# Start-up of the decoder-layer kernel: order of the constant loads on the sync queue, placement of the vector engine's initial zeroing, and an early Exp on the scalar engine

A Trainium2 kernel in raw Bass, reviewed for correctness before it was run.

## The reference

~~~python
import numpy as np
import jax
import jax.numpy as jnp
def _softmax(x, axis=-1):
    return jax.nn.softmax(x, axis=axis)
def _gelu(x):
    return jax.nn.gelu(x, approximate=True)
def _silu(x):
    return jax.nn.silu(x)
def _sigmoid(x):
    return jax.nn.sigmoid(x)
def _layernorm(x, axis=-1, eps=1e-05):
    m = jnp.mean(x, axis=axis, keepdims=True)
    v = jnp.var(x, axis=axis, keepdims=True)
    return (x - m) / jnp.sqrt(v + eps)
def _scatter_add(tgt, idx, src, axis=0):
    return tgt.at[idx].add(src)
def _segment_sum(src, seg, n):
    return jax.ops.segment_sum(src, seg, n)
kernel_name = 'mk_decoder_postln_d1_seqx_r8_b22e7a'
def setup_inputs(seed: int=0):
    np.random.seed(seed)
    _w = jnp.asarray
    def _rec_inputs():
        import jax
        import jax.numpy as jnp
        _rk = jax.random.key(seed)
        x = -0.0002928 + 1 * jax.random.normal(jax.random.fold_in(_rk, 1), (8, 256, 128), jnp.float32)
        _lenS = 256 - jax.random.randint(jax.random.fold_in(_rk, 7), (8,), 0, max(1, 256 // 4) + 1, jnp.int32)
        _lenS2 = 64 - jax.random.randint(jax.random.fold_in(_rk, 8), (8,), 0, max(1, 64 // 4) + 1, jnp.int32)
        _ctx_1024P = jax.random.normal(jax.random.fold_in(_rk, 11), (8, 16, 128), jnp.float32)
        _ctx_1024c = jax.random.dirichlet(jax.random.fold_in(_rk, 511), 0.3 * jnp.ones((16,), jnp.float32), (8, 64))
        _ctx_1024t = jnp.einsum('bsk,bkd->bsd', _ctx_1024c, _ctx_1024P)
        _ctx_1024t = _ctx_1024t * jax.lax.rsqrt(jnp.mean(jnp.square(_ctx_1024t)) + 1e-12) * 0.953939
        ctx_1024 = -1.39393e-06 + 0.999914 * (_ctx_1024t + 0.3 * jax.random.normal(jax.random.fold_in(_rk, 611), (8, 64, 128), jnp.float32))
        _validS = jnp.arange(256)[None, :] < _lenS[:, None]
        _validS2 = jnp.arange(64)[None, :] < _lenS2[:, None]
        _causal = jnp.tril(jnp.ones((256, 256), dtype=bool))
        mask_1x1xSxS2_fk1 = jnp.where(jnp.broadcast_to(_validS2[0:1, None, None, :], (1, 1, 256, 64)), 1.0, 0.0).astype(jnp.float32)
        return (x, ctx_1024, mask_1x1xSxS2_fk1)
    x, ctx_1024, mask_1x1xSxS2_fk1 = _rec_inputs()
    def _L0_attn_setup():
        import jax, jax.numpy as jnp
        import numpy as np
        B, S, D = (2, 256, 128)
        H = 16
        HD = D // H
        def _rope_tables(seq_len, head_dim, dtype):
            pos = jnp.arange(seq_len, dtype=dtype)
            inv = jnp.power(10000.0, -2.0 * jnp.arange(head_dim // 2, dtype=dtype) / head_dim)
            ang = pos[:, None] * inv[None, :]
            cos_pos = jnp.repeat(jnp.cos(ang), 2, axis=-1)
            sin_pos = jnp.repeat(jnp.sin(ang), 2, axis=-1)
            return (cos_pos, sin_pos)
        def _rotate_half_interleaved(x):
            x2 = jnp.stack([-x[..., 1::2], x[..., 0::2]], axis=-1)
            return x2.reshape(x.shape)
        key = jax.random.key(seed)
        ks = jax.random.split(key, 4)
        scale = 1.0 / np.sqrt(D)
        return {'hidden_states': jax.random.normal(ks[0], (B, S, D), jnp.float32), 'Wq': jax.random.normal(ks[1], (D, D), jnp.float32) * scale, 'bq': jnp.zeros((D,), jnp.float32), 'Wk': jax.random.normal(ks[2], (D, D), jnp.float32) * scale, 'bk': jnp.zeros((D,), jnp.float32), 'Wv': jax.random.normal(ks[3], (D, D), jnp.float32) * scale, 'bv': jnp.zeros((D,), jnp.float32)}
    _L0_attn_all = _L0_attn_setup()
    _L0_attn_in = {k: v for k, v in _L0_attn_all.items() if k in ('Wq', 'bq', 'Wk', 'bk', 'Wv', 'bv')}
    del _L0_attn_all
    def _L0_xattn_setup():
        import jax, jax.numpy as jnp
        import numpy as np
        B, S, D, H = (2, 256, 128, 16)
        DEPTH = D // H
        def _split_heads(x):
            b, s, _ = x.shape
            return x.reshape(b, s, H, DEPTH).transpose(0, 2, 1, 3)
        key = jax.random.key(seed)
        ks = jax.random.split(key, 12)
        scale = 1.0 / np.sqrt(D)
        inp = {'query': jax.random.normal(ks[0], (B, S, D), jnp.float32), 'key_': jax.random.normal(ks[1], (B, S, D), jnp.float32), 'value': jax.random.normal(ks[2], (B, S, D), jnp.float32), 'mask': jnp.triu(jnp.ones((S, S), jnp.float32), k=1)[None, None], 'wq_w': jax.random.normal(ks[3], (D, D), jnp.float32) * scale, 'wq_b': jnp.zeros((D,), jnp.float32), 'wk_w': jax.random.normal(ks[4], (D, D), jnp.float32) * scale, 'wk_b': jnp.zeros((D,), jnp.float32), 'wv_w': jax.random.normal(ks[5], (D, D), jnp.float32) * scale, 'wv_b': jnp.zeros((D,), jnp.float32), 'dense_w': jax.random.normal(ks[6], (D, D), jnp.float32) * scale, 'dense_b': jnp.zeros((D,), jnp.float32)}
        return inp
    _L0_xattn_all = _L0_xattn_setup()
    _L0_xattn_in = {k: v for k, v in _L0_xattn_all.items() if k in ('wq_w', 'wq_b', 'wk_w', 'wk_b', 'wv_w', 'wv_b', 'dense_w', 'dense_b')}
    del _L0_xattn_all
    def _L0_ffn_setup():
        import jax, jax.numpy as jnp
        import numpy as np
        HIDDEN = 128
        INTER = 512
        key = jax.random.key(seed)
        k1, k2, k3, k4, k5 = jax.random.split(key, 5)
        hidden_states = jax.random.normal(k1, (4, 256, HIDDEN), dtype=jnp.float32)
        W1 = jax.random.normal(k2, (HIDDEN, INTER), dtype=jnp.float32) * (1.0 / np.sqrt(HIDDEN))
        b1 = jax.random.normal(k3, (INTER,), dtype=jnp.float32) * 0.02
        W2 = jax.random.normal(k4, (INTER, HIDDEN), dtype=jnp.float32) * (1.0 / np.sqrt(INTER))
        b2 = jax.random.normal(k5, (HIDDEN,), dtype=jnp.float32) * 0.02
        return {'hidden_states': hidden_states, 'W1': W1, 'b1': b1, 'W2': W2, 'b2': b2}
    _L0_ffn_all = _L0_ffn_setup()
    _L0_ffn_in = {k: v for k, v in _L0_ffn_all.items() if k in ('W1', 'b1', 'W2', 'b2')}
    del _L0_ffn_all
    return {'x': x, 'ctx_1024': ctx_1024, 'mask_1x1xSxS2_fk1': mask_1x1xSxS2_fk1, 'L0_attn_Wq': _L0_attn_in['Wq'], 'L0_attn_bq': _L0_attn_in['bq'], 'L0_attn_Wk': _L0_attn_in['Wk'], 'L0_attn_bk': _L0_attn_in['bk'], 'L0_attn_Wv': _L0_attn_in['Wv'], 'L0_attn_bv': _L0_attn_in['bv'], 'L0_xattn_wq_w': _L0_xattn_in['wq_w'], 'L0_xattn_wq_b': _L0_xattn_in['wq_b'], 'L0_xattn_wk_w': _L0_xattn_in['wk_w'], 'L0_xattn_wk_b': _L0_xattn_in['wk_b'], 'L0_xattn_wv_w': _L0_xattn_in['wv_w'], 'L0_xattn_wv_b': _L0_xattn_in['wv_b'], 'L0_xattn_dense_w': _L0_xattn_in['dense_w'], 'L0_xattn_dense_b': _L0_xattn_in['dense_b'], 'L0_ffn_W1': _L0_ffn_in['W1'], 'L0_ffn_b1': _L0_ffn_in['b1'], 'L0_ffn_W2': _L0_ffn_in['W2'], 'L0_ffn_b2': _L0_ffn_in['b2']}
def reference(x, ctx_1024, mask_1x1xSxS2_fk1, L0_attn_Wq, L0_attn_bq, L0_attn_Wk, L0_attn_bk, L0_attn_Wv, L0_attn_bv, L0_xattn_wq_w, L0_xattn_wq_b, L0_xattn_wk_w, L0_xattn_wk_b, L0_xattn_wv_w, L0_xattn_wv_b, L0_xattn_dense_w, L0_xattn_dense_b, L0_ffn_W1, L0_ffn_b1, L0_ffn_W2, L0_ffn_b2):
    import jax
    import jax.numpy as jnp
    def _L0_attn_ref(hidden_states, Wq, bq, Wk, bk, Wv, bv):
        import jax, jax.numpy as jnp
        import numpy as np
        B, S, D = (2, 256, 128)
        H = 16
        HD = D // H
        def _rope_tables(seq_len, head_dim, dtype):
            pos = jnp.arange(seq_len, dtype=dtype)
            inv = jnp.power(10000.0, -2.0 * jnp.arange(head_dim // 2, dtype=dtype) / head_dim)
            ang = pos[:, None] * inv[None, :]
            cos_pos = jnp.repeat(jnp.cos(ang), 2, axis=-1)
            sin_pos = jnp.repeat(jnp.sin(ang), 2, axis=-1)
            return (cos_pos, sin_pos)
        def _rotate_half_interleaved(x):
            x2 = jnp.stack([-x[..., 1::2], x[..., 0::2]], axis=-1)
            return x2.reshape(x.shape)
        b, s, d = hidden_states.shape
        q = hidden_states @ Wq + bq
        k = hidden_states @ Wk + bk
        v = hidden_states @ Wv + bv
        q = q.reshape(b, s, H, HD).transpose(0, 2, 1, 3)
        k = k.reshape(b, s, H, HD).transpose(0, 2, 1, 3)
        v = v.reshape(b, s, H, HD).transpose(0, 2, 1, 3)
        cos_pos, sin_pos = _rope_tables(s, HD, hidden_states.dtype)
        q = q * cos_pos + _rotate_half_interleaved(q) * sin_pos
        k = k * cos_pos + _rotate_half_interleaved(k) * sin_pos
        scores = jnp.einsum('bhqd,bhkd->bhqk', q, k) / jnp.sqrt(jnp.asarray(HD, hidden_states.dtype))
        probs = jax.nn.softmax(scores, axis=-1)
        ctx = jnp.einsum('bhqk,bhkd->bhqd', probs, v)
        ctx = ctx.transpose(0, 2, 1, 3).reshape(b, s, d)
        return ctx
    def _L0_xattn_ref(query, key_, value, mask, wq_w, wq_b, wk_w, wk_b, wv_w, wv_b, dense_w, dense_b):
        import jax, jax.numpy as jnp
        import numpy as np
        B, S, D, H = (2, 256, 128, 16)
        DEPTH = D // H
        def _split_heads(x):
            b, s, _ = x.shape
            return x.reshape(b, s, H, DEPTH).transpose(0, 2, 1, 3)
        q = _split_heads(query @ wq_w.T + wq_b)
        k = _split_heads(key_ @ wk_w.T + wk_b)
        v = _split_heads(value @ wv_w.T + wv_b)
        logits = jnp.einsum('bhqd,bhkd->bhqk', q, k) / jnp.sqrt(jnp.float32(DEPTH))
        logits = logits + mask * -1000000000.0
        attn = jax.nn.softmax(logits, axis=-1)
        out = jnp.einsum('bhqk,bhkd->bhqd', attn, v)
        out = out.transpose(0, 2, 1, 3).reshape(query.shape[0], -1, D)
        return out @ dense_w.T + dense_b
    def _L0_ffn_ref(hidden_states, W1, b1, W2, b2):
        import jax, jax.numpy as jnp
        import numpy as np
        HIDDEN = 128
        INTER = 512
        h = jax.nn.relu(jnp.einsum('bsh,hi->bsi', hidden_states, W1) + b1)
        return jnp.einsum('bsi,ih->bsh', h, W2) + b2
    x = _layernorm(x + _L0_attn_ref(x, L0_attn_Wq, L0_attn_bq, L0_attn_Wk, L0_attn_bk, L0_attn_Wv, L0_attn_bv), axis=-1)
    x = _layernorm(x + _L0_xattn_ref(x, ctx_1024, ctx_1024, mask_1x1xSxS2_fk1, L0_xattn_wq_w, L0_xattn_wq_b, L0_xattn_wk_w, L0_xattn_wk_b, L0_xattn_wv_w, L0_xattn_wv_b, L0_xattn_dense_w, L0_xattn_dense_b), axis=-1)
    x = _layernorm(x + _L0_ffn_ref(x, L0_ffn_W1, L0_ffn_b1, L0_ffn_W2, L0_ffn_b2), axis=-1)
    return x
_drawn_inputs = setup_inputs
def setup_inputs(seed=0):
    import zlib
    import numpy as np
    out = dict(_drawn_inputs(seed))
    spreads = {'L0_attn_bq': (0.0, 0.8),
     'L0_attn_bk': (0.0, 0.8),
     'L0_attn_bv': (0.0, 0.1),
     'L0_xattn_wq_b': (0.0, 0.339),
     'L0_xattn_wk_b': (0.0, 0.8),
     'L0_xattn_wv_b': (0.0, 0.1),
     'L0_xattn_dense_b': (0.0, 0.1)}
    factors = {'L0_ffn_b1': 5.121, 'L0_ffn_b2': 3.43}
    for name, (base, spread) in spreads.items():
        noise = np.random.default_rng([zlib.crc32(name.encode()), seed]).standard_normal(out[name].shape)
        drawn = base * np.exp(spread * noise) if base else spread * noise
        out[name] = jnp.asarray(drawn.astype(out[name].dtype))
    for name, factor in factors.items():
        out[name] = (out[name] * factor).astype(out[name].dtype)
    return out
~~~

## The kernel before

This version passed the check below.

Parts that the change does not touch are left out, as marked.

~~~python
from contextlib import ExitStack
import concourse.bass as bass
from concourse import mybir
F32 = mybir.dt.float32
F32R = mybir.dt.float32r
ALU = mybir.AluOpType
ACT = mybir.ActivationFunctionType
AX = mybir.AxisListType
P = 128
B, S, D = 8, 256, 128
SC = 64
H, HD = 16, 8
FF = 512
QT = S // P
QUADS, HQ = 4, 4
PAIRS = H // 2
FC = FF // P
STRIP = 32
CELL = 16
QROWS = HQ * HD
NROWS = 3 * QROWS
MROWS = 2 * HQ
EPS = 1e-5
MASK_SCALE = -1e9
KSCALE = HD ** -0.5
FIRST = [("ident", P), ("wq", D), ("wk", D), ("bq", 1), ("bk", 1), ("head_of_row", HQ)]
SECOND = [("cos", 2 * S), ("sin", 2 * S), ("wv", D), ("bv", D)]
LATER = [("wqx", D), ("wkx", D), ("wvx", D), ("dense", D), ("w1", FF), ("w2", FC * D), ("bqx", 1), ("bkx", 1),
# ... lines 29 to 35 left out
FIRST_AT, FIRST_N = columns(FIRST)
SECOND_AT, SECOND_N = columns(SECOND)
LATER_AT, LATER_N = columns(LATER)
def real(b):
    return 0 <= b < B
SPACES = ("q0", "q1", "k", "b0", "b1")
USES = (
# ... lines 43 to 51 left out
ONCE = ("vxb", "kxp", "vxa")
FIRST_E, LAST_E = -2, 13
SPACE_OF = {use: space for use, _, space in USES}
# ... lines 55 to 63 left out
TURN = turns()
def build(nc, x_d, xT_d, ctxT_d, first_d, second_d, later_d, out_d):
    with ExitStack() as ctx:
        def sb(name, shape):
            return ctx.enter_context(nc.sbuf_tensor(name, shape, F32))
        def psum(name, shape):
            return ctx.enter_context(nc.psum_tensor(name, shape, F32))
        def sem(name):
            return ctx.enter_context(nc.semaphore(name))
        def sems(name, n):
            return [sem(f"{name}{j}") for j in range(n)]
        z_self = [nc.dram_tensor(f"z_self{b}", [8, P, S], F32, kind="Internal").ap() for b in range(2)]
        z_qx = nc.dram_tensor("z_qx", [3, P, S], F32, kind="Internal").ap()
        z_kx = nc.dram_tensor("z_kx", [3, P, B, SC], F32, kind="Internal").ap()
        first = sb("first_sb", [P, FIRST_N])
        second = sb("second_sb", [P, SECOND_N])
        later = sb("later_sb", [P, LATER_N])
        def const(name):
            for array, at in ((first, FIRST_AT), (second, SECOND_AT), (later, LATER_AT)):
                if name in at:
                    return array[:, at[name][0]:at[name][0] + at[name][1]]
            raise KeyError(name)
        xT = sb("xT_sb", [P, 2, S])
        x_res = sb("x_res", [P, QT, D])
        ctxT = sb("ctxT_sb", [P, B, 2, SC])
        qk = sb("qk", [P, 2, S])
        qk_swapped = sb("qk_swapped", [P, 2, S])
        qk_cos = sb("qk_cos", [P, 2, S])
        qk_sin = sb("qk_sin", [P, 2, S])
        qk_rope = sb("qk_rope", [P, 2, S])
        qk_parts = sb("qk_parts", [P, 4, S])
        q_rows = sb("q_rows", [P, 2, QUADS, S])
        k_diag = sb("k_diag", [P, 2, HQ, QUADS, S])
        v_ones = sb("v_ones", [P, 2, QT, H, 3 * CELL])
        neg_max = sb("neg_max", [P, QUADS, QT, HQ])
        max_parts = sb("max_parts", [P, QUADS, QT, P // QT])
        probs = sb("probs", [P, QUADS, HQ, QT, S])
        ctxvT = sb("ctxvT", [P, 2, S])
        recip1 = sb("recip1", [P, QT * H])
        att1 = sb("att1", [P, QT, D])
        sum1 = sb("sum1", [P, QT, D])
        x1 = sb("x1", [P, QT, D])
        x1_bias = sb("x1_bias", [P, QT, D])
        x1T = sb("x1T", [P, S])
        qx = sb("qx", [P, S])
        qx_parts = sb("qx_parts", [P, 2, S])
        qx_slots = sb("qx_slots", [P, QUADS, S])
        kx = sb("kx", [P, B, SC])
        kx_parts = sb("kx_parts", [P, 2, B, SC])
        kx_diag = sb("kx_diag", [P, 2, QUADS, HQ, SC])
        vx_ones = sb("vx_ones", [P, B, PAIRS, STRIP])
        neg_maxx = sb("neg_maxx", [P, QT * QUADS, HQ])
        maxx_parts = sb("maxx_parts", [P, QT * QUADS, STRIP])
        probsx = sb("probsx", [P, PAIRS, S])
        attvT = sb("attvT", [P, 2, S])
        recip2 = sb("recip2", [P, QT * H])
        att2 = sb("att2", [P, QT, D])
        att2T = sb("att2T", [P, S])
        sum2 = sb("sum2", [P, QT, D])
        x2 = sb("x2", [P, QT, D])
        x2_bias = sb("x2_bias", [P, QT, D])
        x2T = sb("x2T", [P, S])
        hT = sb("hT", [P, FC, S])
        sum3 = sb("sum3", [P, QT, D])
        y = sb("y", [P, QT, D])
        stats = sb("stats", [P, 3, QT, 6])
        mean_var = sb("mean_var", [P, 3, QT, 2])
        rstd = sb("rstd", [P, 3, QT])
        minus_half = sb("minus_half", [P, QT])
        var_eps = sb("var_eps", [P, 3, QT])
        mask_neg = sb("mask_neg", [P, S])
        mask_parts = sb("mask_parts", [P, S])
        mask_hi = sb("mask_hi", [P, S])
        key_of_row = sb("key_of_row", [P, 8 * SC])
        scores_qk = psum("scores_qk", [P, 2, 1024])
        scores_kq = psum("scores_kq", [P, 1024])
        bank = psum("bank", [P, 2, 512])
        written = {space: sem(f"written_{space}") for space in SPACES}
        read = {space: sem(f"read_{space}") for space in SPACES}
        def made(use, b):
            space, before = TURN[use, b]
            return written[space], before + 1
        def taken(use, b):
            space, before = TURN[use, b]
            return read[space], before + 1
        def earlier(use, b):
            space, before = TURN[use, b]
            return read[space], before
        def misc(use):
            return bank[:, SPACES.index(SPACE_OF[use]) - 3, :]
        def by_query(use):
            return scores_qk[:, SPACES.index(SPACE_OF[use]), :]
        first_in, second_in, later_in, ctxT_in = sem("first_in"), sem("second_in"), sem("later_in"), sem("ctxT_in")
        diag_zeroed, rows_zeroed, parts_zeroed = sems("diag_zeroed", 2), sem("rows_zeroed"), sem("parts_zeroed")
        ones_cleared, ones_placed, kx_cleared = sem("ones_cleared"), sem("ones_placed"), sem("kx_cleared")
        mask_step, consts_ready = sem("mask_step"), sem("consts_ready")
        xT_in, xres_in = sems("xT_in", 2), sem("xres_in")
        qk_swap_in = sem("qk_swap_in")
        rope_cos, rope_sin, rope_done = sem("rope_cos"), sem("rope_sin"), sem("rope_done")
        qk_hi_done, qk_lo_done = sem("qk_hi_done"), sem("qk_lo_done")
        z_hi_out, z_lo_out, q_in, k_in = sem("z_hi_out"), sem("z_lo_out"), sems("q_in", 2), sems("k_in", 2)
        diag_ready, kx_heads_in = sems("diag_ready", 2), sem("kx_heads_in")
        max_hi_done, max_split = sems("max_hi_done", QUADS), sems("max_split", QUADS)
        recip1_done, sum1_done = sem("recip1_done"), sem("sum1_done")
        stats_done, aggr_done, var_done, rstd_done = (sems(n, 3) for n in ("stats_done", "aggr_done", "var_done", "rstd_done"))
        x1_done, x1b_done, qx_hi_done, qx_lo_done = sem("x1_done"), sem("x1b_done"), sem("qx_hi_done"), sem("qx_lo_done")
        qx_out, qx_in = sem("qx_out"), sem("qx_in")
        kx_hi_done, kx_lo_done, kx_out, kx_in = sem("kx_hi_done"), sem("kx_lo_done"), sem("kx_out"), sems("kx_in", 2)
        maxx_hi_done, maxx_split = sem("maxx_hi_done"), sem("maxx_split")
        recip2_done, x2_done, x2b_done, y_done, stored = sem("recip2_done"), sem("x2_done"), sem("x2b_done"), sem("y_done"), sem("stored")
        def rope_cosine(eng, ops, b):
            eng.wait_ge(*taken("qkp", b))
            if b:
                eng.wait_ge(rope_done, b)
            ops.tensor_tensor(qk_cos[:], qk[:], const("cos").rearrange("p (j c) -> p j c", j=2), ALU.mult
                              ).then_inc(rope_cos, 1)
        def rope_sine(eng, ops, b):
            eng.wait_ge(qk_swap_in, 32 * (b + 1))
            ops.tensor_tensor(qk_sin[:], qk_swapped[:], const("sin").rearrange("p (j c) -> p j c", j=2), ALU.mult
                              ).then_inc(rope_sin, 1)
        def rope_sum(eng, ops, b):
            eng.wait_ge(rope_cos, b + 1)
            eng.wait_ge(rope_sin, b + 1)
            if b:
                eng.wait_ge(qk_lo_done, b)
            ops.tensor_tensor(qk_rope[:], qk_cos[:], qk_sin[:], ALU.add).then_inc(rope_done, 1)
        def qk_low(eng, ops, b):
            eng.wait_ge(qk_hi_done, b + 1)
            if b:
                eng.wait_ge(z_lo_out, 16 * b)
            ops.tensor_tensor(qk_parts[:, 1:4:2, :].bitcast(F32R), qk_rope[:], qk_parts[:, 0:4:2, :],
                              ALU.subtract).then_inc(qk_lo_done, 1)
        block = ctx.enter_context(nc.Block())
        @block.sync
        def _(sp):
            def load_first():
                sp.dma_start(first[:], first_d).then_inc(first_in, 16)
            def load_second():
                sp.dma_start(second[:], second_d).then_inc(second_in, 16)
            def load_later():
                sp.dma_start(later[:], later_d).then_inc(later_in, 16)
            def load_ctxT():
                sp.dma_start(ctxT[:], ctxT_d).then_inc(ctxT_in, 16)
            def load_xT(b):
                if b > 1:
                    sp.wait_ge(*made("v", b - 2))
                sp.dma_start(xT[:, b % 2, :], xT_d[b]).then_inc(xT_in[b % 2], 16)
# ... lines 211 to 234 left out
                    for g in range(QUADS):
                        sp.wait_ge(*made(f"E{g}1", b - 2))
                        sp.wait_ge(*made(f"E{g}0", b - 2))
            def load_q(b):
                rows_free(b)
                q_image = z_self[b % 2][0:3].rearrange("s (r g) c -> (s r) g c", g=QUADS)
                sp.dma_start(q_rows[0:NROWS, b % 2, :, :], q_image).then_inc(q_in[b % 2], 16)
            def load_k(b):
                rows_free(b)
                k_image = z_self[b % 2][3:6].rearrange("s (r h g) c -> (s r) h g c", h=HQ, g=QUADS)
                if b < 2:
                    sp.wait_ge(diag_zeroed[b], 1)
                for h in range(HQ):
                    sp.dma_start(k_diag[h:NROWS:HQ, b % 2, h, :, :], k_image[:, h, :, :]).then_inc(k_in[b % 2], 16)
            def load_x(b):
                if b:
                    sp.wait_ge(sum1_done, b)
                sp.dma_start(x_res[:], x_d[b].rearrange("(t p) d -> p t d", p=P)).then_inc(xres_in, 16)
            def kx_image():
                z = z_kx.rearrange("s p b c -> p s (b c)")
                sp.wait_ge(kx_hi_done, 1)
                sp.dma_start(z[:, 1:3, :], kx_parts[:, 0:1, :, :].rearrange("p o b c -> p o (b c)").to_broadcast([P, 2, B * SC])
                             ).then_inc(kx_out, 16)
                sp.wait_ge(kx_lo_done, 1)
                sp.dma_start(z[:, 0, :], kx_parts[:, 1, :, :].rearrange("p b c -> p (b c)")).then_inc(kx_out, 16)
            def load_kx(b):
                k_image = z_kx[:, :, b, :].rearrange("s (r h g) c -> (s r) h g c", h=HQ, g=QUADS)
                sp.wait_ge(kx_out, 32)
                sp.wait_ge(kx_cleared, 1)
                if b > 1:
                    sp.wait_ge(*made("Y0", b - 2))
                    sp.wait_ge(*made("Y1", b - 2))
                for h in range(HQ):
                    sp.dma_start(kx_diag[h:NROWS:HQ, b % 2, :, h, :], k_image[:, h, :, :]).then_inc(kx_in[b % 2], 16)
            def qx_image_high(b):
                if b:
                    sp.wait_ge(qx_in, 16 * b)
                sp.wait_ge(qx_hi_done, b + 1)
                sp.dma_start(z_qx.rearrange("s p c -> p s c")[:, 0:2, :], qx_parts[:, 0:1, :].to_broadcast([P, 2, S])
                             ).then_inc(qx_out, 16)
            def qx_image_low(b):
                if b:
                    sp.wait_ge(qx_in, 16 * b)
                sp.wait_ge(qx_lo_done, b + 1)
                sp.dma_start(z_qx[2], qx_parts[:, 1, :]).then_inc(qx_out, 16)
            def load_qx(b):
                sp.wait_ge(qx_out, 32 * (b + 1))
                if b:
                    sp.wait_ge(*made("Y0", b - 1))
                    sp.wait_ge(*made("Y1", b - 1))
                sp.dma_start(qx_slots[0:NROWS, :, :], z_qx.rearrange("s (r g) c -> (s r) g c", g=QUADS)).then_inc(qx_in, 16)
            def store(b):
                sp.wait_ge(y_done, b + 1)
                sp.dma_start(out_d[b].rearrange("(t p) d -> p t d", p=P), y[:]).then_inc(stored, 16)
            for e in range(-56, 14):
                if e == -36:
                    load_first()
                if real(e + 2):
                    swap(e + 2)
                if real(e - 2):
                    load_kx(e - 2)
                if e == -56:
                    load_later()
                if real(e - 1):
                    load_x(e - 1)
                if real(e - 2):
                    qx_image_high(e - 2)
                    qx_image_low(e - 2)
                    load_qx(e - 2)
                if real(e - 6):
                    store(e - 6)
                if real(e + 1):
                    load_q(e + 1)
                if e == -29:
                    load_ctxT()
                if real(e + 1):
                    load_k(e + 1)
                if real(e + 3):
                    load_xT(e + 3)
                if e == 0:
                    kx_image()
                if real(e + 2):
                    images_high(e + 2)
                if e == -3:
                    load_second()
                if real(e + 2):
                    images_low(e + 2)
            sp.wait_ge(stored, 16 * (B + 1))
        @block.tensor
        def _(pe):
            ident = const("ident")
            qr_r, kd_r = q_rows[:].bitcast(F32R), k_diag[:].bitcast(F32R)
            qxs_r, kxd_r = qx_slots[:].bitcast(F32R), kx_diag[:].bitcast(F32R)
            mask_r, keys_r = mask_parts[:].bitcast(F32R), key_of_row[:].bitcast(F32R)
            def written_by(mm, use):
                mm.then_inc(written[SPACE_OF[use]], 1)
            def qk_proj(b):
                pe.wait_ge(xT_in[b % 2], 16 * (b // 2 + 1))
                if TURN["qkp", b][1]:
                    pe.wait_ge(*earlier("qkp", b))
                o = misc("qkp")
                pe.matmul(o[:, 0:S], const("wq"), xT[:, b % 2, :], start=True, stop=True)
                mm = pe.matmul(o[:, S:2 * S], const("wk"), xT[:, b % 2, :], start=True, stop=True)
                written_by(mm, "qkp")
            def v_proj(b):
                pe.wait_ge(xT_in[b % 2], 16 * (b // 2 + 1))
                pe.wait_ge(second_in, 16)
                if TURN["v", b][1]:
                    pe.wait_ge(*earlier("v", b))
                for t in range(QT):
                    mm = pe.matmul(misc("v")[:, t * P:(t + 1) * P], xT[:, b % 2, t * P:(t + 1) * P], const("wv"),
                                   start=True, stop=True)
                written_by(mm, "v")
            def max_scores(b, g, t):
                use = f"M{g}{t}"
                pe.wait_ge(q_in[b % 2], 16 * (b // 2 + 1))
                pe.wait_ge(k_in[b % 2], 64 * (b // 2 + 1))
                if TURN[use, b][1]:
                    pe.wait_ge(*earlier(use, b))
                for h in range(0, HQ, 2):
                    mm = pe.matmul(by_query(use)[:, h * S:(h + 2) * S], qr_r[0:NROWS, b % 2, g, t * P:(t + 1) * P],
                                   kd_r[0:NROWS, b % 2, h:h + 2, g, :], start=True, stop=True)
                written_by(mm, use)
            def max_transposes(b, g):
                pe.wait_ge(max_split[g], b + 1)
                if TURN[f"mT{g}", b][1]:
                    pe.wait_ge(*earlier(f"mT{g}", b))
                mm = pe.transpose(misc(f"mT{g}")[:, 0:P], max_parts[:, g, :, :], ident)
                written_by(mm, f"mT{g}")
            def exp_scores(b, g, half):
                use = f"E{g}{half}"
                pe.wait_ge(*taken(f"mT{g}", b))
                if b < 2:
                    pe.wait_ge(diag_ready[b], 1)
                if TURN[use, b][1]:
                    pe.wait_ge(*earlier(use, b))
                for j in range(2):
                    for kt in range(QT):
                        mm = pe.matmul(scores_kq[:, (2 * j + kt) * S:(2 * j + kt + 1) * S],
                                       kd_r[:, b % 2, 2 * half + j, g, kt * P:(kt + 1) * P], qr_r[:, b % 2, g, :],
# ... lines 375 to 415 left out
            def kx_proj():
                pe.wait_ge(later_in, 16)
                pe.wait_ge(ctxT_in, 16)
                if TURN["kxp", 0][1]:
                    pe.wait_ge(*earlier("kxp", 0))
                mm = pe.matmul(misc("kxp"), const("wkx"), ctxT[:, :, 0, :], start=True, stop=True)
                written_by(mm, "kxp")
            def vx_proj(part):
                use = ("vxa", "vxb")[part]
                pe.wait_ge(later_in, 16)
                pe.wait_ge(ctxT_in, 16)
                if TURN[use, 0][1]:
                    pe.wait_ge(*earlier(use, 0))
# ... lines 429 to 518 left out
            def ffn_down(b):
# ... lines 520 to 527 left out
                written_by(mm, "w2")
            pe.wait_ge(first_in, 16)
            for e in range(-2, 14):
                if real(e - 1):
# ... lines 532 to 613 left out
        def _(act):
# ... lines 615 to 650 left out
            def exp(b, g, half):
                use = f"E{g}{half}"
                act.wait_ge(*made(use, b))
                if b:
                    act.wait_ge(*made(f"PV{g // 2}", b - 1))
                ins = nc.scalar.activation(probs[:, g, 2 * half:2 * half + 2, :, :], scores_kq[:], ACT.Exp)
                read_by(ins, use)
            def pv_copy(b, half):
# ... lines 659 to 666 left out
                    act.wait_ge(*made("qx", b - 1))
                ins = nc.scalar.copy(x1T[:], misc("x1T")[:, 0:S])
                read_by(ins, "x1T")
            def qx_copy(b):
                act.wait_ge(*made("qx", b))
                if b:
                    act.wait_ge(qx_lo_done, b)
                ins = nc.scalar.activation(qx[:], misc("qx")[:, 0:S], ACT.Identity, bias=const("bqx"))
                read_by(ins, "qx")
            def maxxT(b):
                act.wait_ge(*made("mxT", b))
                if b == 0:
                    act.wait_ge(rows_zeroed, 2)
                if b:
                    act.wait_ge(*made("Y0", b - 1))
                    act.wait_ge(*made("Y1", b - 1))
                for g in range(QUADS):
                    ins = nc.scalar.copy(qx_slots[max_rows, g, :].bitcast(F32R), misc("mxT")[STRIP * g:STRIP * g + MROWS, 0:S])
                read_by(ins, "mxT")
            def expx(b, half):
                use = f"Y{half}"
                act.wait_ge(*made(use, b))
                if b:
                    act.wait_ge(*made("pvx", b - 1))
                ins = nc.scalar.activation(probsx[:, 4 * half:4 * half + 4, :], scores_kq[:], ACT.Exp)
                read_by(ins, use)
            def pvx_copy(b):
                act.wait_ge(*made("pvx", b))
                if b:
                    act.wait_ge(*made("pxT", b - 1))
                ins = nc.scalar.copy(attvT[:], misc("pvx").rearrange("p (j c) -> p j c", j=2))
                read_by(ins, "pvx")
            def att2T_copy(b):
                act.wait_ge(*made("a2T", b))
                if b:
                    act.wait_ge(*made("dn", b - 1))
                ins = nc.scalar.copy(att2T[:], misc("a2T")[:, 0:S])
                read_by(ins, "a2T")
            def x2T_copy(b):
                act.wait_ge(*made("x2T", b))
                if b:
                    act.wait_ge(*made("w1a", b - 1))
                    act.wait_ge(*made("w1b", b - 1))
                ins = nc.scalar.copy(x2T[:], misc("x2T")[:, 0:S])
                read_by(ins, "x2T")
            def relu(b, half):
                use = ("w1a", "w1b")[half]
                act.wait_ge(*made(use, b))
                if b:
                    act.wait_ge(*made("w2", b - 1))
                for j in range(2):
                    c = 2 * half + j
                    ins = nc.scalar.activation(hT[:, c, :], misc(use)[:, j * S:(j + 1) * S], ACT.Relu, bias=const("b1")[:, c:c + 1])
                read_by(ins, use)
            act.wait_ge(first_in, 16)
            for e in range(-3, 12):
                if real(e - 1):
                    exp(e - 1, 2, 1)
                if real(e - 3):
                    pvx_copy(e - 3)
                if real(e):
                    maxT(e, 0)
                if real(e - 1):
                    exp(e - 1, 3, 0)
                if real(e):
                    exp(e, 0, 1)
                if real(e - 1):
                    pv_copy(e - 1, 1)
                if e == -1:
                    diag_heads(0)
                if real(e):
                    exp(e, 0, 0)
                    maxT(e, 1)
                if real(e - 3):
                    att2T_copy(e - 3)
                if real(e):
                    maxT(e, 2)
                    exp(e, 1, 0)
                    maxT(e, 3)
                    exp(e, 1, 1)
                if real(e - 4):
                    x2T_copy(e - 4)
                if real(e):
                    exp(e, 3, 1)
                if real(e - 2):
                    maxxT(e - 2)
                if real(e + 3):
                    qk_copy(e + 3)
                if e == -2:
                    kx_heads()
                if real(e):
                    exp(e, 2, 0)
                if real(e - 1):
                    x1T_copy(e - 1)
                if real(e):
                    pv_copy(e, 0)
                if real(e - 2):
                    expx(e - 2, 1)
                if real(e - 1):
                    qx_copy(e - 1)
                if real(e - 4):
                    relu(e - 4, 1)
                if e == -2:
                    diag_heads(1)
                if real(e - 2):
                    expx(e - 2, 0)
                if real(e - 4):
                    relu(e - 4, 0)
        @block.vector
        def _(dve):
            def read_by(ins, use):
                ins.then_inc(read[SPACE_OF[use]], 1)
            def clear_diag():
                nc.vector.memset(k_diag[:, 0, :, :, :], 0.0).then_inc(diag_zeroed[0], 1)
                nc.vector.memset(q_rows[NROWS:P, :, :, :], 0.0).then_inc(rows_zeroed, 1)
                nc.vector.memset(qx_slots[NROWS:P, :, :], 0.0).then_inc(rows_zeroed, 1)
                nc.vector.memset(max_parts[:], 0.0)
                nc.vector.memset(maxx_parts[:], 0.0)
                nc.vector.memset(y[:], 0.0).then_inc(stored, 16)
            def reduce(b, g, t):
                use = f"Xm{t}" if g == "x" else f"M{g}{t}"
                dve.wait_ge(*made(use, b))
                if b:
                    dve.wait_ge(*((maxx_split, b) if g == "x" else (max_split[g], b)))
                out = neg_maxx[:, t * QUADS:(t + 1) * QUADS, :] if g == "x" else neg_max[:, g, t, :]
                ins = nc.vector.tensor_reduce(out, by_query(use).rearrange("p (h k) -> p h k", k=SC if g == "x" else S), AX.X,
                                              ALU.max, negate=True)
                read_by(ins, use)
            def split_max(b, g):
                dve.wait_ge(*taken(f"M{g}0", b))
                dve.wait_ge(*taken(f"M{g}1", b))
                if b:
                    dve.wait_ge(*made(f"mT{g}", b - 1))
                nc.vector.tensor_copy(max_parts[:, g, :, 0:HQ].bitcast(F32R), neg_max[:, g, :, :]).then_inc(max_hi_done[g], 1)
                dve.wait_ge(max_hi_done[g], b + 1)
                nc.vector.tensor_tensor(max_parts[:, g, :, HQ:MROWS].bitcast(F32R), neg_max[:, g, :, :],
                                        max_parts[:, g, :, 0:HQ], ALU.subtract).then_inc(max_split[g], 1)
            def split_maxx(b):
                dve.wait_ge(*taken("Xm0", b))
                dve.wait_ge(*taken("Xm1", b))
                if b:
                    dve.wait_ge(*made("mxT", b - 1))
                nc.vector.tensor_copy(maxx_parts[:, :, 0:HQ].bitcast(F32R), neg_maxx[:]).then_inc(maxx_hi_done, 1)
                dve.wait_ge(maxx_hi_done, b + 1)
                nc.vector.tensor_tensor(maxx_parts[:, :, HQ:MROWS].bitcast(F32R), neg_maxx[:], maxx_parts[:, :, 0:HQ],
                                        ALU.subtract).then_inc(maxx_split, 1)
            def norm_stats(n, b, src):
                for t in range(QT):
                    ins = nc.vector.bn_stats(stats[:, n, t, :], src[:, t, :])
                ins.then_inc(stats_done[n], 1)
                dve.wait_ge(stats_done[n], b + 1)
                for t in range(QT):
                    ins = nc.vector.bn_aggr(mean_var[:, n, t, :], stats[:, n, t, :])
                ins.then_inc(aggr_done[n], 1)
                dve.wait_ge(aggr_done[n], b + 1)
                nc.vector.tensor_scalar(var_eps[:, n, :], mean_var[:, n, :, 1], EPS, None, ALU.add).then_inc(var_done[n], 1)
            def normalize(n, b, src, out, out_done):
                dve.wait_ge(rstd_done[n], b + 1)
                for t in range(QT):
                    ins = nc.vector.tensor_scalar(out[:, t, :], src[:, t, :], mean_var[:, n, t, 0:1], rstd[:, n, t:t + 1],
                                                  ALU.subtract, ALU.mult)
                ins.then_inc(out_done, 1)
            def rope_first():
                dve.wait_ge(second_in, 16)
                rope_cosine(dve, nc.vector, 0)
            def qk_high(b):
                dve.wait_ge(rope_done, b + 1)
                if b:
# ... lines 835 to 900 left out
            def mask_consts():
                dve.wait_ge(later_in, 16)
                nc.vector.tensor_copy(key_of_row[:].bitcast(F32R), const("key_of_row"))
                nc.vector.tensor_scalar(mask_neg[:], const("mask"), MASK_SCALE, None, ALU.mult).then_inc(mask_step, 1)
                dve.wait_ge(mask_step, 1)
                nc.vector.tensor_copy(mask_hi[:].bitcast(F32R), mask_neg[:])
                nc.vector.tensor_copy(mask_parts[0:SC, :].bitcast(F32R), mask_neg[0:SC, :]).then_inc(mask_step, 1)
                dve.wait_ge(mask_step, 2)
                nc.vector.tensor_tensor(mask_parts[SC:P, :].bitcast(F32R), mask_neg[SC:P, :], mask_hi[SC:P, :], ALU.subtract
                                        ).then_inc(consts_ready, 1)
            def attention2(b):
                dve.wait_ge(*made("pxT", b))
                if b:
                    dve.wait_ge(*made("a2T", b - 1))
                pvxT = misc("pxT").rearrange("p (h c) -> p h c", c=CELL)
                nc.vector.reciprocal(recip2[:], pvxT[:, :, HD]).then_inc(recip2_done, 1)
                dve.wait_ge(recip2_done, b + 1)
                ins = nc.vector.tensor_tensor(att2[:].rearrange("p t (h c) -> p (t h) c", c=HD), pvxT[:, :, 0:HD],
                                              recip2[:].rearrange("p (h o) -> p h o", o=1).to_broadcast([P, QT * H, HD]), ALU.mult)
                read_by(ins, "pxT")
            def residual2(b):
                dve.wait_ge(*made("dn", b))
                dve.wait_ge(x1b_done, b + 1)
                if b:
                    dve.wait_ge(x2_done, b)
                ins = nc.vector.tensor_tensor(sum2[:], misc("dn")[:, 0:S].rearrange("p (t d) -> p t d", t=QT), x1_bias[:], ALU.add)
                read_by(ins, "dn")
            def stats2(b):
                dve.wait_ge(*taken("dn", b))
                norm_stats(1, b, sum2)
            def normalize2(b):
                if b:
                    dve.wait_ge(x2b_done, b)
                    dve.wait_ge(*made("x2T", b - 1))
                normalize(1, b, sum2, x2, x2_done)
            def residual3(b):
                dve.wait_ge(*made("w2", b))
                dve.wait_ge(x2b_done, b + 1)
                if b:
                    dve.wait_ge(y_done, b)
                ins = nc.vector.tensor_tensor(sum3[:], misc("w2")[:, 0:S].rearrange("p (t d) -> p t d", t=QT), x2_bias[:], ALU.add)
                read_by(ins, "w2")
            def stats3(b):
                dve.wait_ge(*taken("w2", b))
                norm_stats(2, b, sum3)
            def normalize3(b):
                dve.wait_ge(stored, 16 * (b + 1))
                normalize(2, b, sum3, y, y_done)
            for e in range(-35, 14):
                if real(e - 3):
                    reduce(e - 3, "x", 1)
                if e == 1:
                    mask_consts()
                if e == 0:
                    kx_split()
                if real(e - 2):
                    attention1(e - 2)
                if real(e - 3):
                    reduce(e - 3, "x", 0)
                    split_maxx(e - 3)
                if real(e - 4):
                    residual2(e - 4)
                if real(e - 2):
                    residual1(e - 2)
                if real(e):
                    reduce(e, 1, 1)
                if real(e - 2):
                    stats1(e - 2)
                if e == -1:
                    clear_diag()
                if e == -35:
                    rope_first()
                if real(e):
                    reduce(e, 0, 1)
                if real(e - 6):
                    residual3(e - 6)
                if real(e - 2):
                    normalize1(e - 2)
                if e == -1:
                    place_vx(0)
                if real(e):
                    reduce(e, 0, 0)
                if real(e - 4):
                    stats2(e - 4)
                if real(e):
                    split_max(e, 0)
                if e == -16:
                    rope_sum(dve, nc.vector, 0)
                if real(e):
                    reduce(e, 2, 1)
                if real(e - 4):
                    normalize2(e - 4)
                if real(e - 2):
                    qx_high(e - 2)
                if real(e - 6):
                    stats3(e - 6)
                if e == -1:
                    place_vx(1)
                if real(e):
                    reduce(e, 3, 1)
                    reduce(e, 3, 0)
                if real(e - 6):
                    normalize3(e - 6)
                if real(e):
                    reduce(e, 1, 0)
                if real(e + 2):
                    qk_high(e + 2)
                if real(e - 3):
                    attention2(e - 3)
                if real(e):
                    split_max(e, 1)
                if e == -2:
                    qk_low(dve, nc.vector, 0)
                if real(e):
                    reduce(e, 2, 0)
                if real(e + 1):
                    place_v(e + 1)
                if e == -26:
                    rope_sine(dve, nc.vector, 0)
                if real(e):
                    split_max(e, 2)
                    split_max(e, 3)
        @block.gpsimd
        def _(pool):
# ... lines 1025 to 1028 left out
            def clear_v():
                nc.gpsimd.memset(v_ones[:], 0.0).then_inc(ones_cleared, 1)
                pool.wait_ge(ones_cleared, 2)
                nc.gpsimd.memset(v_ones[:, :, :, :, CELL + HD:CELL + HD + 1], 1.0).then_inc(ones_placed, 1)
            def clear_diag():
                nc.gpsimd.memset(k_diag[:, 1, :, :, :], 0.0).then_inc(diag_zeroed[1], 1)
            def inverse_std(n, b):
# ... lines 1036 to 1055 left out
            def rope(b, step):
                pool.wait_ge(second_in, 16)
                (rope_cosine, rope_sine, rope_sum)[step](pool, nc.gpsimd, b)
            for e in range(-20, 14):
                if 0 < e + 1 < B:
                    rope(e + 1, 2)
                if e == -20:
                    clear_diag()
                if 0 < e + 1 < B:
                    qk_low(pool, nc.gpsimd, e + 1)
# ... lines 1066 to 1103 left out
def kernel(**inputs):
# ... lines 1105 to 1137 left out
    args = [nc.dram_tensor(n, v.shape, mybir.dt.from_np(v.dtype), kind="ExternalInput").ap() for n, v in arrays.items()]
    out = nc.dram_tensor("out", (B, S, D), F32, kind="ExternalOutput").ap()
# ... lines 1140 to 1142 left out
~~~

## The change

The change tidies and shortens the kernel's start. The sync engine's loop begins at trip -3 and issues `load_xT(0)`, then the first, second, context and later constants, so that what the first projection needs is issued first. The vector engine does its zeroing in `clear_diag` at its first trip, while the loads are in flight. The scalar engine runs a one-column `ACT.Exp` on a zeroed scratch tensor before it waits for constants, so that the activation table is in place before real work arrives.

~~~diff
--- before.py
+++ after.py
@@ -125,8 +125,9 @@
         x2T = sb("x2T", [P, S])
         hT = sb("hT", [P, FC, S])
         sum3 = sb("sum3", [P, QT, D])
         y = sb("y", [P, QT, D])
+        warm = sb("warm", [P, 2])
         stats = sb("stats", [P, 3, QT, 6])
         mean_var = sb("mean_var", [P, 3, QT, 2])
         rstd = sb("rstd", [P, 3, QT])
         minus_half = sb("minus_half", [P, QT])
@@ -152,9 +153,9 @@
         def misc(use):
             return bank[:, SPACES.index(SPACE_OF[use]) - 3, :]
         def by_query(use):
             return scores_qk[:, SPACES.index(SPACE_OF[use]), :]
-        first_in, second_in, later_in, ctxT_in = sem("first_in"), sem("second_in"), sem("later_in"), sem("ctxT_in")
+        warm_zeroed, first_in, second_in, later_in, ctxT_in = sem("warm_zeroed"), sem("first_in"), sem("second_in"), sem("later_in"), sem("ctxT_in")
         diag_zeroed, rows_zeroed, parts_zeroed = sems("diag_zeroed", 2), sem("rows_zeroed"), sem("parts_zeroed")
         ones_cleared, ones_placed, kx_cleared = sem("ones_cleared"), sem("ones_placed"), sem("kx_cleared")
         mask_step, consts_ready = sem("mask_step"), sem("consts_ready")
         xT_in, xres_in = sems("xT_in", 2), sem("xres_in")
@@ -285,17 +286,13 @@
                 sp.dma_start(qx_slots[0:NROWS, :, :], z_qx.rearrange("s (r g) c -> (s r) g c", g=QUADS)).then_inc(qx_in, 16)
             def store(b):
                 sp.wait_ge(y_done, b + 1)
                 sp.dma_start(out_d[b].rearrange("(t p) d -> p t d", p=P), y[:]).then_inc(stored, 16)
-            for e in range(-56, 14):
-                if e == -36:
-                    load_first()
+            for e in range(-3, 14):
                 if real(e + 2):
                     swap(e + 2)
                 if real(e - 2):
                     load_kx(e - 2)
-                if e == -56:
-                    load_later()
                 if real(e - 1):
                     load_x(e - 1)
                 if real(e - 2):
                     qx_image_high(e - 2)
@@ -304,21 +301,20 @@
                 if real(e - 6):
                     store(e - 6)
                 if real(e + 1):
                     load_q(e + 1)
-                if e == -29:
-                    load_ctxT()
-                if real(e + 1):
                     load_k(e + 1)
                 if real(e + 3):
                     load_xT(e + 3)
                 if e == 0:
                     kx_image()
+                if e == -3:
+                    load_first()
+                    load_second()
+                    load_ctxT()
+                    load_later()
                 if real(e + 2):
                     images_high(e + 2)
-                if e == -3:
-                    load_second()
-                if real(e + 2):
                     images_low(e + 2)
             sp.wait_ge(stored, 16 * (B + 1))
         @block.tensor
         def _(pe):
@@ -717,8 +713,10 @@
                 for j in range(2):
                     c = 2 * half + j
                     ins = nc.scalar.activation(hT[:, c, :], misc(use)[:, j * S:(j + 1) * S], ACT.Relu, bias=const("b1")[:, c:c + 1])
                 read_by(ins, use)
+            act.wait_ge(warm_zeroed, 1)
+            nc.scalar.activation(warm[:, 1:2], warm[:, 0:1], ACT.Exp)
             act.wait_ge(first_in, 16)
             for e in range(-3, 12):
                 if real(e - 1):
                     exp(e - 1, 2, 1)
@@ -776,8 +774,9 @@
         def _(dve):
             def read_by(ins, use):
                 ins.then_inc(read[SPACE_OF[use]], 1)
             def clear_diag():
+                nc.vector.memset(warm[:, 0:1], 0.0).then_inc(warm_zeroed, 1)
                 nc.vector.memset(k_diag[:, 0, :, :, :], 0.0).then_inc(diag_zeroed[0], 1)
                 nc.vector.memset(q_rows[NROWS:P, :, :, :], 0.0).then_inc(rows_zeroed, 1)
                 nc.vector.memset(qx_slots[NROWS:P, :, :], 0.0).then_inc(rows_zeroed, 1)
                 nc.vector.memset(max_parts[:], 0.0)
@@ -957,18 +956,18 @@
                     attention1(e - 2)
                 if real(e - 3):
                     reduce(e - 3, "x", 0)
                     split_maxx(e - 3)
+                if e == -35:
+                    clear_diag()
                 if real(e - 4):
                     residual2(e - 4)
                 if real(e - 2):
                     residual1(e - 2)
                 if real(e):
                     reduce(e, 1, 1)
                 if real(e - 2):
                     stats1(e - 2)
-                if e == -1:
-                    clear_diag()
                 if e == -35:
                     rope_first()
                 if real(e):
                     reduce(e, 0, 1)
~~~

## The check

The check is the build for the chip, then a run in the instruction-level simulator with its race detector on. The run must end, and the outputs must be finite and agree with the reference within bounds. The ways it can end:

A. it passes
B. a data race: two accesses to the same memory (SBUF, PSUM or DRAM) that nothing orders, a PSUM bank conflict among them
C. a semaphore race: a wait that different increments can meet, or an increment or clear that is not ordered with a wait and can change what the wait sees
D. deadlock or hang: instructions wait on each other for ever, whether the build finds the cycle, the simulator stops, or the run times out
E. NaN or inf turns up in an output or on the way
F. wrong values: finite, but they differ from the reference by more than the check allows
G. a read of memory that was never written or still holds another tile's data, or an access out of bounds
H. the build refuses the kernel: no space, an operand or instruction that the hardware rules do not allow, or a check of the builder such as low-precision accumulation
I. the chip stops the program with an error

## The review, before the run

**Sync order and deadlock.** The old loop ran from -56, but its trips below -3 held only constant loads. The smallest trip with batch work is -3, through `real(e + 3)`, so `range(-3, 14)` drops no batch. Trip -3 now issues `load_xT(0)`, first, second, ctxT and later, and none of the five waits. The first wait comes in trip -2 with `swap(0)`, when every load has been issued. That was also true before, so no new cycle can form. `load_q` with `load_k`, and `images_high` with `images_low`, are merged under the same conditions in the same order.

**Constants read without their own wait.** This place deserves the least trust. `load_later` was the first DMA and is now the last of the five, so a reader that leaned on queue order would be exposed. The Trainium skill's "DMA: Bandwidth & Descriptors" says that completion is not FIFO per issuing engine, so only semaphores count. The visible readers are these:
- PE and ACT each execute `wait_ge(first_in, 16)` before their loops, which covers `ident`, `wq`, `wk`, `bq` and `bk`.
- `v_proj`, `rope_first` and the pool's `rope` wait for `second_in`. Later DVE work follows `rope_first` in program order.
- `kx_proj` and `vx_proj` wait for both `later_in` and `ctxT_in`, and `mask_consts` waits for `later_in`.
- `qx_copy` and `relu` read `bqx` and `b1` after `made(...)`. PE signals those after its own `later_in` wait, so the order is transitive.
- Readers in the omitted lines are unchanged and passed before, so they have waits unless the checker credits queue order.

**`clear_diag` moved from trip -1 to -35.** It contains no wait, and nothing precedes it on DVE. Besides `warm[:, 0:1]`, it writes `k_diag[:, 0]`, the upper rows of `q_rows` and `qx_slots`, `max_parts`, `maxx_parts` and `y`. These are initial values, so running earlier only places them before more events.
- `load_k(0)` still waits for `diag_zeroed[0]` at 1. The pool still zeroes the other half under `diag_zeroed[1]`.
- `maxxT(0)` still waits for `rows_zeroed` at 2, and the two increments remain.
- `max_parts` is zeroed before `split_max` on the same engine. PE reads it after `max_split`.

**`stored`.** The `y` memset gives 16 and the eight stores give 128. The final wait is 16*(8+1) = 144. `normalize3(0)` needs 16, which only the memset can supply, since `store(0)` waits for `y_done`. `normalize3(b)` then needs store b-1. The move leaves this unchanged.

**The warm activation.** DVE writes `warm[:, 0:1]` and increments `warm_zeroed` once. ACT waits for 1, reads column 0 and writes column 1. No other instruction touches the tensor. The read is initialised and exp(0) = 1 is finite. The DVE increment belongs to its first instruction and depends on nothing, so ACT cannot be held forever. The missing increment is harmless because no other instruction touches column 1. The call takes the same default scale and bias as the existing Exp calls.

**Space.** `warm` adds 8 bytes per partition. The visible tensors, with about 11 KB estimated for `later`, come to roughly 193 KB per partition. The Trainium skill's "SBUF — State Buffer" gives about 208 KiB usable. One extra semaphore joins fewer than 100, against the 256 on the core, of which some are reserved. Later tensors shift by a multiple of four bytes, so fp32 alignment holds.

**PSUM, layouts and numerics.** Bank turns, matmul flags, access patterns and arithmetic are untouched. Faster start-up alters timing, but every handover in `TURN` is still counted by semaphore.

**Chances.** A 94%, B 2%, C 1%, D 1%, E 0.3%, F 0.5%, G 0.5%, H 0.5%, I 0.2%.

Forecast: A

## The result

The version passed the check. It also gave the right result on a Trainium2 chip.

## Which parts matter

Each of these was run through the same check:

- the change without its part at lines 721 to 780 (from `act.wait_ge(first_in, 16)`) of the kernel before: passed the check

## Why

The change passed the check, and it gave the right result on a Trainium2 chip. The change without its part at lines 721 to 780, where the diff's hunks there add the early Exp and the memset that feeds it, passed too. Both forms pass, so the early Exp is not needed to pass the check.

**The early Exp and its handover.** ACT now stops at `act.wait_ge(warm_zeroed, 1)` before its loop. The only increment is on `nc.vector.memset(warm[:, 0:1], 0.0)`, the first line of DVE's `clear_diag`. In DVE's first trip, e = -35, no `real(...)` call applies and `mask_consts` and `kx_split` belong to later trips. So `clear_diag` is the first thing DVE does, and it contains no wait. ACT is always released.

The small slip is to leave `clear_diag` at its old place. `rope_first` runs in trip -35 and `clear_diag` ran in trip -1. `rope_first` calls `rope_cosine`, which waits with `eng.wait_ge(*taken("qkp", b))`. By its name and its place in ACT's loop, `qk_copy(0)` gives that signal; its body is left out. ACT reaches it only after its wait on `warm_zeroed`. DVE would then stand at `rope_first`, before the memset, while ACT stood before its loop: a cycle (not run). Placing `clear_diag` after `rope_first` inside trip -35 would close the same cycle (not run). As long as the memset of `warm` sits inside `clear_diag`, the move to the front is thus a condition of the early Exp.

**The zeroing moved forward.** `clear_diag` writes only initial values. Running earlier puts them ahead of more work, and the printed waits remain: `sp.wait_ge(diag_zeroed[b], 1)` in `load_k` and `act.wait_ge(rows_zeroed, 2)` in `maxxT`. The `y` memset still raises `stored` by 16. `normalize3(0)` needs 16, and the final wait needs 16 * 9 = 144, which is 16 from the memset and 8 * 16 from the stores. Had the memset lost its increment in the move, `normalize3(0)` would wait for ever (not run).

**The loads.** Sync's trip -3 issues `load_xT(0)`, first, second, ctxT and later, none with a wait before it. Nothing in trip -3 waits, so none of these five loads is held back. Each load has a semaphore of its own, and these visible readers wait on it: `pe.wait_ge(first_in, 16)`, `pe.wait_ge(second_in, 16)` in `v_proj`, both `later_in` and `ctxT_in` in `kx_proj` and `vx_proj`, and `later_in` in `mask_consts`. `load_later` went from first place to last. A reader of `later` that had waited only for another of the five loads' semaphores would now be exposed; the full version passed with the race detector on.

**The loop bounds.** The largest offset in sync's loop is `real(e + 3)`, so -3 is the first trip with batch work. A loop starting at -2 would drop `load_xT(0)` and the four constant loads (not run).

**What the evidence does not settle.** No timings are shown, so nothing says whether the start became faster. The bodies of `kx_split`, `kx_heads`, `diag_heads` and `qk_copy`, and PE's loop, are left out; that their accesses are ordered rests on the passing runs. No run isolates the new load order from the moved zeroing.

## On a chip

The full version also gave the right result on a Trainium2 chip; for the run without the early Exp, only the check is shown. Nothing shown says whether the simulator models which activation table is in place: the Trainium skill's "ScalarE: Activation LUTs" says that a function missing from the active set does not fault but gives wrong, smooth-looking values, though a compiler pass normally inserts the load. Whether the early Exp hides that load's cost on the chip rests on nothing shown.

## The review in hindsight

The forecast was right. The step that decided it was "The DVE increment belongs to its first instruction and depends on nothing, so ACT cannot be held forever", together with the finding that nothing precedes `clear_diag` on DVE. Those two close the only new cross-engine wait in the change.

The review treated the moved zeroing and the early Exp as separate matters. They are coupled: with `clear_diag` still behind `rope_first`, the `taken("qkp", b)` wait in `rope_cosine` would very likely have closed a cycle with ACT's new wait. Saying so would have shown why the position matters.

One statement goes further than the printed code. "PE signals those after its own `later_in` wait, so the order is transitive" depends on where PE's loop calls `kx_proj` and `vx_proj`, or on waits in the PE bodies that signal `qx`, `w1a` and `w1b`, and those lines are left out. The run agrees with it. The counts for `stored`, the loop bounds and the space estimate hold.

## What to carry to other kernels

When an engine gains a wait before its main loop, find the instruction that releases it and check that nothing earlier in that other engine's program waits, even indirectly, for the engine now held. When loads are reordered, check each reader against the semaphore of its own load, since DMAs from one engine need not complete in issue order. When a loop's lower bound is raised, work out the first trip with work from the largest offset in the body, and see that one-time actions fall on a trip that still exists.
